# A change to a kernel

A Trainium2 kernel in raw Bass. Each change is traced through the code before it is run; then its result is given, and at the end why.

## The inputs

From the reference program:

~~~python
kernel_name = 'mk_gnn_resnorm_d4_gnn_r32_5cd20b'
~~~

The reference program's inputs, by name, type and shape:

~~~text
x: float32 [3125, 64]
src: int32 [103125]
dst: int32 [103125]
edge_attr_3: float32 [103125, 3]
edge_attr_32: float32 [103125, 32]
L0_gnn_W1: float32 [64, 64]
L0_gnn_a_src1: float32 [4, 16]
L0_gnn_a_dst1: float32 [4, 16]
L0_gnn_b1: float32 [64]
L0_gnn_W2: float32 [64, 64]
L0_gnn_a_src2: float32 [1, 64]
L0_gnn_a_dst2: float32 [1, 64]
L0_gnn_b2: float32 [64]
L1_gnn_q1_w: float32 [64, 64]
L1_gnn_q1_b: float32 [64]
L1_gnn_k1_w: float32 [64, 64]
L1_gnn_k1_b: float32 [64]
L1_gnn_v1_w: float32 [64, 64]
L1_gnn_v1_b: float32 [64]
L1_gnn_e1_w: float32 [32, 64]
L1_gnn_s1_w: float32 [64, 64]
L1_gnn_s1_b: float32 [64]
L1_gnn_q2_w: float32 [64, 64]
L1_gnn_q2_b: float32 [64]
L1_gnn_k2_w: float32 [64, 64]
L1_gnn_k2_b: float32 [64]
L1_gnn_v2_w: float32 [64, 64]
L1_gnn_v2_b: float32 [64]
L1_gnn_e2_w: float32 [32, 64]
L1_gnn_s2_w: float32 [64, 64]
L1_gnn_s2_b: float32 [64]
L1_gnn_skip_w: float32 [128, 64]
L1_gnn_skip_b: float32 [64]
L2_gnn_Wd1: float32 [3, 64]
L2_gnn_bd1: float32 [64]
L2_gnn_g1: float32 [64]
L2_gnn_b1: float32 [64]
L2_gnn_Wd2: float32 [64, 64]
L2_gnn_bd2: float32 [64]
L2_gnn_g2: float32 [64]
L2_gnn_b2: float32 [64]
L2_gnn_W1: float32 [64, 64]
L2_gnn_W2: float32 [64, 64]
L2_gnn_W3: float32 [64, 64]
~~~

## The kernel

This version passes the check below. Parts that the changes do not touch are left out, as marked.

~~~python
import numpy as np
import concourse.bass as bass
from concourse import mybir
from contextlib import ExitStack
N, E, D = 3125, 103125, 64
NP, NT = 125, 25
T = 128
J = 4
W = J * T
G = 102
U = 3
B = 6
assert B % U == 0 and G % B == 0
S = G * W
EP = 2 * S
TILES = EP // T
BIG = 1.0e30
OOB = 1.0e6
EPS = 1e-5
DE = 32
MLP_IN = ["gat1", "gat2"]
KINDS = ["gat1", "gat2", "tc1", "tc2", "pt", "gc1", "gc2"]
CI, CB, CM, CN = 0, 128, 256, 320
CE, CO = CN + NT, CN + NT + 128
CW = CO + 128
def shape_constants():
    c = np.zeros((128, CW), np.float32)
    c[:, CI:CI + 128] = np.eye(128)
    c[:64, CB:CB + 64] = 1
    c[64:, CB + 64:CB + 128] = 1
    for k in range(2):
        c[k::2, CE + 128 * k:CE + 128 * k + 128] = np.eye(128)[k::2]
    f = np.arange(64)
    c[:64, CM:CM + 64] = f[:, None] // 16 == f[None, :] // 16
    c[:NP, CN:CN + NT] = np.arange(N).reshape(NP, NT)
    return c
def build(nc, a):
    f32, bf16, i32 = mybir.dt.float32, mybir.dt.bfloat16, mybir.dt.int32
    ALU, ACT, AX = mybir.AluOpType, mybir.ActivationFunctionType, mybir.AxisListType.X
# ... lines 40 to 42 left out
    def sb(name, shape, dt=f32):
        return ctx.enter_context(nc.sbuf_tensor(name, shape, dt))
    def dram(name, shape, dt=f32):
        return nc.dram_tensor(name, shape, dt, kind="Internal").ap()
    sems = {}
    def sem(name):
        if name not in sems:
            sems[name] = ctx.enter_context(nc.semaphore(name))
        return sems[name]
    def need(eng, name, value):
        if not isinstance(value, int) or value > 0:
            eng.wait_ge(sem(name), value)
    with ctx:
# ... lines 56 to 68 left out
        X = sb("X", [NP, NT, D])
        H = sb("H", [NP, NT, D])
        scratch = [sb(f"scratch{i}", [128, NT, D]) for i in range(3)]
        tmp, SK = [t[0:NP] for t in scratch[0:2]], scratch[2][0:NP]
        TT = sb("TT", [128, NT, 256])
        R = sb("R", [NP, NT, 128])
# ... lines 75 to 110 left out
        M = [sb(f"M{i}", [128, W + 1]) for i in range(U)]
# ... lines 112 to 116 left out
        O = [sb(f"O{i}", [128, 2, J, 128]) for i in range(U)]
        O3 = [o[:, :, :, 0:64] for o in O]
        mg = sb("mg", [128, 3])
        mgb = sb("mgb", [64, 3])
        mw = sb("mw", [64, 6])
        parity = sb("parity", [64, 2])
        ps = [ctx.enter_context(nc.psum_tensor(f"ps{i}", [128, 512], f32)) for i in range(8)]
        pX, pS, pV, pR, pN, pD = ps[0], ps[1], ps[2:5], ps[5], ps[6], ps[7]
        flat = lambda t: t.rearrange("p t c -> p (t c)")
        bc = lambda t: t.unsqueeze(2).to_broadcast([NP, NT, 64])
        class Chain:
            def __init__(self, name):
                self.eng, self.sem, self.n = None, sem(name), 0
            def __call__(self, instruction):
                self.n += 1
                instruction.then_inc(self.sem, 1)
                self.eng.wait_ge(self.sem, self.n)
        node_chain = Chain("vector_chain")
        def dve_chain(dve):
            node_chain.eng = dve
            return node_chain
        MG = G // 2
        LAG = 7
        K = 2 * J
        BATCHES = G // U + 1
        LATE = [m for m in range(G, 2 * (MG - 1) + LAG + 1) if m % 2]
        assert MG % U == 0 and len(LATE) == U and LAG >= 2 * U + 1
        mu = mspread = pR
        mv = pV[2][:, 0:U * K]
        rootT = pV[2][0:U * K, 128:256]
        parts = lambda t: [t[:, :, :].rearrange("p t c -> p (t c)")[:, W * j:W * j + W] for j in range(3)]
        ring = parts(scratch[0]) + parts(scratch[1])
        first = parts(scratch[2])
        second = [t[:, :] for t in ea]
        early = h1T[0:64, :, :].rearrange("p t c -> p (t c)")
        mx = [early[0:7, W * j:W * j + W] for j in range(U)]
        picks = early[0:U * K, U * W:U * W + 64 * U * K]
        msq = sb("msq", [128, W])
        root = sb("root", [128, U * K])
        roots = sb("roots", [U * K, 128])
        def mlp_here(it, m):
            return not isinstance(it, int) or m in LATE or (0 <= m < G and not (m % 2 and m < LAG))
        def mlp_before(kind, it, m):
            m = m // 2 if m < LAG else G - U + LATE.index(m) if m in LATE else m - U
            return G * order(kind) + B * it + m
        def mlp_done(kind, it, m):
            return mlp_before(kind, it, m) + 1
        def mlp_group(it, m):
            return (m - LAG * (m % 2)) // 2
        def mlp_lap(kind, it, b):
            return MG // U * order(kind) + it + b // U
        def batch_before(kind, it, i):
            return BATCHES * order(kind) + B // U * it + i
        def batch_layers(it, i):
            return LATE if i == BATCHES - 1 else [m for m in range(U * i, U * i + U) if mlp_here(it, m)]
        def batch_columns(m):
            return (BATCHES - 1, K * LATE.index(m)) if m in LATE else (m // U, K * (m % U))
        def mlp_load(sp, kind, it, c):
            b = c // 2
            q = b % U
            if b >= U or order(kind) > 0:
                sp.wait_ge(sem("mlp_products"), mlp_done(kind, it, c - 2 * U))
            g = MG * order(kind) + B // 2 * it + b
            sp.dma_start(mx[q][0:6, :], a["ea3"][ds(g, 1), :, :].rearrange("a p j -> p (a j)")) \
                .then_inc(sem(f"mlp_in{q}"), 16)
        def mlp_product(pe, kind, it, m):
            b = mlp_group(it, m)
            if m % 2:
                pe.wait_ge(sem("mlp_gelus"), mlp_done(kind, it, m - LAG))
                w, x = wd2[:, :], first[b % U]
            else:
                pe.wait_ge(sem(f"mlp_in{b % U}"), 16 * (mlp_lap(kind, it, b) + 1))
                w, x = wd1[:, :], mx[b % U]
            need(pe, "mlp_kept", mlp_before(kind, it, m))
            pe.matmul(mu[:, :], w, x, start=True, stop=True).then_inc(sem("mlp_products"), 1)
        def mlp_keep(act, kind, it, m):
            act.wait_ge(sem("mlp_products"), mlp_done(kind, it, m))
            u = ring[m % (2 * U)]
            act.activation(u, mu[:, :], ACT.Identity, bias=pv4[:, 2 if m % 2 else 5:3 if m % 2 else 6]) \
                .then_inc(sem("mlp_kept"), 1)
            act.wait_ge(sem("mlp_kept"), mlp_done(kind, it, m))
            need(act, "mlp_variances", mlp_before(kind, it, m))
            act.activation(msq[:, :], u, ACT.Square).then_inc(sem("mlp_squared"), 1)
        def mlp_variance(pe, kind, it, m):
            i, column = batch_columns(m)
            pe.wait_ge(sem("mlp_squared"), mlp_done(kind, it, m))
            need(pe, "mlp_logged", batch_before(kind, it, i))
            need(pe, "mlp_roots_kept", batch_before(kind, it, i) - (m < G and m % U == 0))
            for j in range(J):
                last = pe.matmul(mv[:, column + 2 * j:column + 2 * j + 2], msq[:, T * j:T * j + T],
                                 bones[:, 0:128:64], start=True, stop=True)
            last.then_inc(sem("mlp_variances"), 1)
        def batch_roots(act, kind, it, i):
            n = batch_before(kind, it, i)
            act.wait_ge(sem("mlp_variances"), mlp_done(kind, it, batch_layers(it, i)[-1]))
            need(act, "mlp_roots_turned", n)
            act.activation(root[:, :], mv, ACT.Ln, bias=epsc[:, :], scale=1.0 / D).then_inc(sem("mlp_logged"), 1)
            act.wait_ge(sem("mlp_logged"), n + 1)
            act.activation(root[:, :], root[:, :], ACT.Exp, scale=-0.5).then_inc(sem("mlp_rooted"), 1)
        def batch_turn(pe, kind, it, i):
            n = batch_before(kind, it, i)
            pe.wait_ge(sem("mlp_rooted"), n + 1)
            need(pe, "mlp_roots_kept", n)
            pe.transpose(rootT, root[:, :], ident).then_inc(sem("mlp_roots_turned"), 1)
        def batch_keep(dve, kind, it, i):
            dve.wait_ge(sem("mlp_roots_turned"), batch_before(kind, it, i) + 1)
            need(dve, "mlp_spread", mlp_before(kind, it, batch_layers(it, i)[0]))
            dve.tensor_copy(roots[:, :], rootT).then_inc(sem("mlp_roots_kept"), 1)
        def mlp_spread(pe, kind, it, m, product):
            i, row = batch_columns(m)
            pe.wait_ge(sem("mlp_roots_kept"), batch_before(kind, it, i) + 1)
            pe.wait_ge(sem("mlp_kept"), mlp_done(kind, it, product))
            need(pe, "mlp_scaled", mlp_before(kind, it, m))
            for j in range(J):
                r = row + 2 * j
                last = pe.matmul(mspread[:, T * j:T * j + T], picks[:, 64 * r:64 * r + 128], roots[:, :],
                                 start=True, stop=True)
            last.then_inc(sem("mlp_spread"), 1)
        def mlp_scale(dve, kind, it, m):
            u = ring[m % (2 * U)]
            dve.wait_ge(sem("mlp_spread"), mlp_done(kind, it, m))
            dve.tensor_tensor(u, u, mspread[:, :], ALU.mult).then_inc(sem("mlp_scaled"), 1)
        def mlp_gelus(act, kind, it, i):
            layers = batch_layers(it, i)
            for m in layers:
                b, k = mlp_group(it, m), m % 2
                act.wait_ge(sem("mlp_scaled"), mlp_done(kind, it, m))
                if k and (b >= U or order(kind) > 0):
                    act.wait_ge(sem(f"mlp_stored{b % U}"), 16 * mlp_lap(kind, it, b))
                act.activation((second if k else first)[b % U], ring[m % (2 * U)], ACT.Gelu,
                               scale=pv4[:, 3 * k:3 * k + 1], bias=pv4[:, 1 + 3 * k:2 + 3 * k]) \
                    .then_inc(sem("mlp_gelus"), 1)
            for m in layers:
                if m % 2:
                    b = mlp_group(it, m)
                    act.wait_ge(sem("mlp_gelus"), mlp_done(kind, it, m))
                    act.dma_start(dist[ds(MG * order(kind) + B // 2 * it + b, 1), :, :]
                                  .rearrange("a p j -> p (a j)"), second[b % U]) \
                        .then_inc(sem(f"mlp_stored{b % U}"), 16)
        def mlp_due(it, m):
            m = m - U - 1
            return m if mlp_here(it, m) else None
        def mlp_step_pe(pe, kind, it, c, place):
            if place == 1 and c > 0 and mlp_here(it, c - 1):
                mlp_variance(pe, kind, it, c - 1)
            if place == 1 and c % U == 1 and c > U:
                batch_turn(pe, kind, it, c // U - 1)
            if place == (c % U == 1) and mlp_due(it, c) is not None:
                mlp_spread(pe, kind, it, mlp_due(it, c), last_layer(it, c - 1))
            if place == 1 and mlp_here(it, c):
                if mlp_due(it, c) is not None:
                    pe.wait_ge(sem("mlp_scaled"), mlp_done(kind, it, mlp_due(it, c)))
                mlp_product(pe, kind, it, c)
        def last_layer(it, m):
            while not mlp_here(it, m):
                m -= 1
            return m
        def mlp_step_act(act, kind, it, c):
            if c % U == 0 and c > U:
                mlp_gelus(act, kind, it, c // U - 2)
            if c % U == 0 and c > 0:
                batch_roots(act, kind, it, c // U - 1)
            if mlp_here(it, c):
                mlp_keep(act, kind, it, c)
        def mlp_step_dve(dve, kind, it, c, place):
            if c % U == 1 and c > U and place == 1:
                batch_keep(dve, kind, it, c // U - 1)
            if place == (c % U == 1) and mlp_due(it, c) is not None:
                mlp_scale(dve, kind, it, mlp_due(it, c))
        def mlp_tail_pe(pe, kind):
            full = G // U - 1
            mlp_variance(pe, kind, 0, G - 1)
            mlp_spread(pe, kind, 0, G - U - 1, G - 1)
            batch_turn(pe, kind, 0, full)
            for m in batch_layers(0, full):
                mlp_spread(pe, kind, 0, m, G - 1)
            pe.wait_ge(sem("mlp_scaled"), mlp_done(kind, 0, G - 1))
            for m in LATE:
                mlp_product(pe, kind, 0, m)
                mlp_variance(pe, kind, 0, m)
            batch_turn(pe, kind, 0, full + 1)
            for m in LATE:
                mlp_spread(pe, kind, 0, m, LATE[-1])
        def mlp_tail_act(act, kind):
            full = G // U - 1
            batch_roots(act, kind, 0, full)
            mlp_gelus(act, kind, 0, full - 1)
            mlp_gelus(act, kind, 0, full)
            for m in LATE:
                mlp_keep(act, kind, 0, m)
            batch_roots(act, kind, 0, full + 1)
            mlp_gelus(act, kind, 0, full + 1)
        def mlp_tail_dve(dve, kind):
            full = G // U - 1
            mlp_scale(dve, kind, 0, G - U - 1)
            for i in (full, full + 1):
                batch_keep(dve, kind, 0, i)
                for m in batch_layers(0, i):
                    mlp_scale(dve, kind, 0, m)
            for q in range(U):
                dve.wait_ge(sem(f"mlp_stored{q}"), 16 * (MG // U) * (order(kind) + 1))
        def order(kind):
            return KINDS.index(kind)
        def base(kind):
            return G * (int(kind[-1]) - 1) if kind.startswith("gc") else G * order(kind)
        def count(kind, it, c):
            return base(kind) + B * it + c + 1
        def lap(it, c):
            return B // U * it + c // U
        def head(kind):
            return 2 * B if kind in MLP_IN else B
        def rows_merged(kind):
            return sum(1 if k.startswith("gc") else 2 for k in KINDS[:order(kind) + 1])
        def nload(kind):
            return 2 if kind.startswith("gc") else 4 if kind.startswith("gat") else 5
        def loads_before(kind):
            return 16 * (G // U) * sum(nload(k) for k in KINDS[:order(kind)])
        def uses(kind, it, c):
            return (G // U) * order(kind) + lap(it, c)
        def walk(eng, step, head=B):
            for c in range(head):
                step(0, c, c == 0, False)
            with eng.Fori(0, (G - B - head) // B) as it:
                for c in range(head, head + B):
                    step(it, c, False, False)
            for c in range(G - B, G):
                step(0, c, False, c == G - 1)
        def pass_sp(sp, kind):
            gc = kind.startswith("gc")
            if not gc:
                sp.wait_ge(sem(f"{kind}_spread"), 16 * 2 * NT)
            def step(it, c, first, last):
                s = c % U
                g = B * it + c
                n = count(kind, it, c)
                if kind in MLP_IN and c % 2 == 0:
                    mlp_load(sp, kind, it, c)
                need(sp, f"{kind}_gathered{s}", 2 * J * 16 * lap(it, c))
                sp.dma_start(ix[s][:, :], a["src_g"][ds(g, 1), :, :].rearrange("a p j -> p (a j)")) \
                    .then_inc(sem(f"indices{s}"), 16)
                loaded = sem(f"loaded{s}")
                if gc:
                    need(sp, "gc_summed", n - U)
                    for h in range(2):
                        sp.dma_start(fl[s][64 * h:64 * h + 64, 0:W],
                                     flags[ds(g, 1), h, 0:W].to_broadcast([64, W])).then_inc(loaded, 16)
                    return
                need(sp, "shifted", n - U)
                need(sp, "values_turned", n - U)
                for h in range(2):
                    sp.dma_start(fl[s][64 * h:64 * h + 64, :], flags[ds(g, 1), h, :].to_broadcast([64, 2 * W])) \
                        .then_inc(loaded, 16)
                sv = spread.rearrange("(c g j p) f -> c g p j f", c=2, g=G, j=J)
                for h in range(2):
                    sp.dma_start(xd[s][:, :, h, :], sv[h, ds(g, 1)].rearrange("a p j f -> p (a j) f")) \
                        .then_inc(loaded, 16)
                if kind in ("tc1", "tc2"):
                    sp.dma_start(ea[s][0:64, :], a["ea32"][ds(g, 1), :, :].rearrange("a p j -> p (a j)")) \
                        .then_inc(loaded, 16)
                if kind == "pt":
                    sp.dma_start(ea[s][:, :], dist[ds(g, 1), :, :].rearrange("a p j -> p (a j)")) \
                        .then_inc(loaded, 16)
            walk(sp, step, head(kind))
        def pass_pool(pool, kind):
            gc = kind.startswith("gc")
            pool.wait_ge(sem("tables_written"), 16 * (order(kind) + 1))
            def step(it, c, first, last):
                s = c % U
                pool.wait_ge(sem(f"indices{s}"), 16 * (uses(kind, it, c) + 1))
                need(pool, "gc_turned" if gc else "values_turned", count(kind, it, c) - U)
                if not isinstance(it, int):
                    pool.nop(nofuse=True)
                for h in range(2):
                    for j in range(J):
                        k = h * J + j
                        src = table3 if gc else table
                        to = Gt[s][:, j, 0, 64 * h:64 * h + 64] if gc else Gt[s][:, j, h, :]
                        pool.indirect_dma_start(out=to, out_offset=None, in_=src[:, :],
                                                in_offset=on_axis0(ix[s][:, k:k + 1])) \
                            .then_inc(sem(f"{kind}_gathered{s}"), 16)
            walk(pool, step, head(kind))
        def pass_pe(pe, kind):
            gat = kind.startswith("gat")
            edge = None if gat else ident if kind == "pt" else we[int(kind == "tc2")]
            ek = 128 if kind == "pt" else 64
            VS = 2 if gat else U
            def turn(out, s, half, signal):
                if edge is not None:
                    pe.matmul(out[:, :], edge[0:ek, :], ea[s][0:ek, :], start=True, stop=False)
                for j in range(J):
                    rows = Gt[s][:, j, :, :].rearrange("p c f -> p (c f)")[:, half:256:2]
                    cols = out[:, T * j:T * j + T]
                    if edge is None:
                        last = pe.transpose(cols, rows, ident)
                    else:
                        last = pe.matmul(cols, rows, ident, start=False, stop=(j == J - 1))
                last.then_inc(sem(signal), 1)
            def turn_targets(it, c):
                s = c % U
                n = count(kind, it, c)
                pe.wait_ge(sem(f"loaded{s}"), loads_before(kind) + 16 * nload(kind) * (lap(it, c) + 1))
                need(pe, "spread_out", n - 1)
                for j in range(J):
                    last = pe.transpose(pX[:, T * j:T * j + T],
                                        xd[s][:, j, :, :].rearrange("p c f -> p (c f)"), ident)
                last.then_inc(sem("targets_turned"), 1)
            def turn_sources(it, c):
                s = c % U
                n = count(kind, it, c)
                pe.wait_ge(sem(f"{kind}_gathered{s}"), 2 * J * 16 * (lap(it, c) + 1))
                need(pe, "combined", n - 1)
                turn(pS, s, 0, "logits_turned")
                need(pe, "weighed", n - VS)
                turn(pV[c % VS], s, 1, "values_turned")
            def score(it, c):
                s = c % U
                n = count(kind, it, c)
                pe.wait_ge(sem("combined"), n)
                need(pe, "arguments", n - 1)
                pe.matmul(pR[:, :], bones8[:, :], sr[:, :], start=True, stop=True).then_inc(sem("scored"), 1)
            def turn_back(it, c):
                s = c % U
                n = count(kind, it, c)
                pe.wait_ge(sem("denominated"), n)
                need(pe, "evacuated", n - 1)
                for j in range(J):
                    out, part = pD[:, T * j:T * j + T], den[s][:, T * j:T * j + T]
                    if gat:
                        pe.matmul(out, part, even, start=True, stop=False)
                        pe.matmul(out, M[s][:, T * j + 1:T * j + T + 1], odd, start=False, stop=True)
                    else:
                        pe.transpose(out, part, ident)
                pe.wait_ge(sem("numerated"), n)
                for j in range(J):
                    last = pe.transpose(pN[:, T * j:T * j + T], num[s][:, T * j:T * j + T], ident)
                last.then_inc(sem("turned_back"), 1)
            def step(it, c, first, last):
                s = c % U
                if not last:
                    turn_targets(it, c + 1)
                if kind in ("tc1", "tc2"):
                    score(it, c)
                if gat:
                    mlp_step_pe(pe, kind, it, c, 0)
                if not last:
                    turn_sources(it, c + 1)
                if not first:
                    turn_back(it, c - 1)
                if gat:
                    mlp_step_pe(pe, kind, it, c, 1)
            turn_targets(0, 0)
            turn_sources(0, 0)
            walk(pe, step, head(kind))
            turn_back(0, G - 1)
            if gat:
                mlp_tail_pe(pe, kind)
        def sum_pe(pe, kind):
            def turn_back(it, c):
                s = c % U
                n = count(kind, it, c)
                pe.wait_ge(sem("gc_summed"), n)
                need(pe, "gc_evacuated", n - 1)
                for j in range(J):
                    last = pe.transpose(pN[:, T * j:T * j + T], num[s][:, T * j:T * j + T], ident)
                last.then_inc(sem("gc_back"), 1)
            def step(it, c, first, last):
                s = c % U
                n = count(kind, it, c)
                pe.wait_ge(sem(f"{kind}_gathered{s}"), 2 * J * 16 * (lap(it, c) + 1))
                need(pe, "gc_summed", n - U)
                for j in range(J):
                    turned = pe.transpose(pV[s][:, T * j:T * j + T], Gt[s][:, j, 0, :], ident)
                turned.then_inc(sem("gc_turned"), 1)
                if not first:
                    turn_back(it, c - 1)
            walk(pe, step)
            turn_back(0, G - 1)
        def merge_states(dve, kind, gc):
            chain = dve_chain(dve)
            if gc:
                dve.wait_ge(sem("gc_summed"), base(kind) + G)
                chain(dve.tensor_copy(mg[:, 1:2], num[U - 1][:, W - 1:W]))
            else:
                dve.wait_ge(sem("numerated"), base(kind) + G)
                dve.wait_ge(sem("denominated"), base(kind) + G)
                chain(dve.tensor_copy(mg[:, 0:1], M[U - 1][:, W:W + 1]))
                chain(dve.tensor_copy(mg[:, 1:2], num[U - 1][:, W - 1:W]))
                chain(dve.tensor_copy(mg[:, 2:3], den[U - 1][:, W - 1:W]))
            dve.sem_inc(sem("last"), 1)
            dve.wait_ge(sem("moved"), 16 * (order(kind) + 1))
            if gc:
                chain(dve.scalar_tensor_tensor(mw[:, 4:5], mgb[:, 1:2], cross[:, 0:1], mg[0:64, 1:2],
                                               ALU.mult, ALU.add))
            else:
                chain(dve.tensor_tensor(mw[:, 0:1], mgb[:, 0:1], crossb[:, :], ALU.add))
                chain(dve.tensor_tensor(mw[:, 1:2], mw[:, 0:1], mg[0:64, 0:1], ALU.max))
                chain(dve.tensor_tensor(mw[:, 2:3], mg[0:64, 0:1], mw[:, 1:2], ALU.subtract))
                chain(dve.tensor_tensor(mw[:, 3:4], mw[:, 0:1], mw[:, 1:2], ALU.subtract))
                dve.sem_inc(sem("merge_arg"), 1)
                dve.wait_ge(sem("merge_exp"), order(kind) + 1)
                chain(dve.tensor_tensor(mgb[:, 1:2], mgb[:, 1:2], mw[:, 3:4], ALU.mult))
                chain(dve.tensor_tensor(mgb[:, 2:3], mgb[:, 2:3], mw[:, 3:4], ALU.mult))
                chain(dve.scalar_tensor_tensor(mw[:, 4:5], mg[0:64, 1:2], mw[:, 2:3], mgb[:, 1:2],
                                               ALU.mult, ALU.add))
                chain(dve.scalar_tensor_tensor(mw[:, 5:6], mg[0:64, 2:3], mw[:, 2:3], mgb[:, 2:3],
                                               ALU.mult, ALU.add))
                if kind.startswith("gat"):
                    chain(dve.tensor_tensor(mw[:, 5:6], mw[:, 5:6], parity[:, 0:1], ALU.mult))
                    chain(dve.scalar_tensor_tensor(mw[:, 5:6], mw[:, 1:2], parity[:, 1:2], mw[:, 5:6],
                                                   ALU.mult, ALU.add))
            dve.sem_inc(sem("merged"), 1)
        def sum_dve(dve, kind):
            def step(it, c, first, last):
                s = c % U
                n = count(kind, it, c)
                dve.wait_ge(sem(f"loaded{s}"), loads_before(kind) + 16 * nload(kind) * (lap(it, c) + 1))
                dve.wait_ge(sem("gc_turned"), n)
                need(dve, "gc_back", n - U)
                need(dve, "gc_summed", n - 1)
                dve.tensor_tensor_scan(num[s][:, :], fl[s][:, 0:W], pV[s][:, :], num[s - 1][:, W - 1:W],
                                       ALU.mult, ALU.add).then_inc(sem("gc_summed"), 1)
            walk(dve, step)
            merge_states(dve, kind, True)
        def pass_dve(dve, kind):
            tc, gat = kind in ("tc1", "tc2"), kind.startswith("gat")
            tc_base = base(kind) - base("tc1")
            logit = pR if tc else sl if gat else sr
            def spread_targets(it, c):
                s = c % U
                n = count(kind, it, c)
                dve.wait_ge(sem("targets_turned"), n)
                dve.wait_ge(sem(f"loaded{s}"), loads_before(kind) + 16 * nload(kind) * (lap(it, c) + 1))
                dve.tensor_tensor_scan(ex[s][:, :], fl[s][:, 0:W], pX[:, :], ex[s - 1][:, W - 1:W],
                                       ALU.mult, ALU.add).then_inc(sem("spread_out"), 1)
            def step(it, c, first, last):
                s = c % U
                n = count(kind, it, c)
                new = fl[s][:, W:2 * W]
                dve.wait_ge(sem("spread_out"), n)
                dve.wait_ge(sem("logits_turned"), n)
                dve.tensor_tensor(sr[:, :], pS[:, :], ex[s][:, :], ALU.mult if tc else ALU.add) \
                    .then_inc(sem("combined"), 1)
                if not last:
                    spread_targets(it, c + 1)
                if gat:
                    dve.wait_ge(sem("combined"), n)
                    dve.scalar_tensor_tensor(sl[:, :], sr[:, :], 0.2, sr[:, :], ALU.mult, ALU.max) \
                        .then_inc(sem("logits"), 1)
                if not first:
                    weigh(it, c - 1)
                if gat:
                    need(dve, "turned_back", n - U)
                dve.tensor_copy(M[s][:, 0:1], M[s - 1][:, W:W + 1]).then_inc(sem("max_carried"), 1)
                if tc:
                    dve.wait_ge(sem("scored"), n - base("tc1"))
                elif gat:
                    dve.wait_ge(sem("logits"), n)
                else:
                    dve.wait_ge(sem("combined"), n)
                dve.tensor_tensor_scan(M[s][:, 1:W + 1], new, logit[:, :], M[s - 1][:, W:W + 1],
                                       ALU.add, ALU.max).then_inc(sem("maxima"), 1)
                if not first:
                    sum_denominators(it, c - 1)
                dve.wait_ge(sem("max_carried"), n)
                dve.wait_ge(sem("maxima"), n)
                need(dve, "exponentiated", n - 1)
                dve.tensor_tensor(arg[:, W:2 * W], logit[:, :], M[s][:, 1:W + 1], ALU.subtract) \
                    .then_inc(sem("arguments"), 1)
                dve.tensor_tensor(arg[:, 0:W], M[s][:, 0:W], new, ALU.add).then_inc(sem("shifted"), 1)
                if gat:
                    mlp_step_dve(dve, kind, it, c, 0)
                if not first:
                    sum_numerators(it, c - 1)
                dve.wait_ge(sem("shifted"), n)
                dve.tensor_tensor(arg[:, 0:W], arg[:, 0:W], M[s][:, 1:W + 1], ALU.subtract) \
                    .then_inc(sem("decays"), 1)
                if gat:
                    mlp_step_dve(dve, kind, it, c, 1)
            def weigh(it, c):
                s = c % U
                n = count(kind, it, c)
                dve.wait_ge(sem("exponentiated"), n)
                dve.wait_ge(sem("values_turned"), n)
                need(dve, "numerated", n - 1)
                values = pV[c % (2 if gat else U)]
                dve.tensor_tensor(pv[:, :], ap[:, W:2 * W], values[:, :], ALU.mult) \
                    .then_inc(sem("weighed"), 1)
            def sum_denominators(it, c):
                s = c % U
                n = count(kind, it, c)
                need(dve, "turned_back", n - U)
                need(dve, "denominated", n - 1)
                dve.tensor_tensor_scan(den[s][:, :], ap[:, 0:W], ap[:, W:2 * W], den[s - 1][:, W - 1:W],
                                       ALU.mult, ALU.add).then_inc(sem("denominated"), 1)
            def sum_numerators(it, c):
                s = c % U
                dve.wait_ge(sem("weighed"), count(kind, it, c))
                dve.tensor_tensor_scan(num[s][:, :], ap[:, 0:W], pv[:, :], num[s - 1][:, W - 1:W],
                                       ALU.mult, ALU.add).then_inc(sem("numerated"), 1)
            spread_targets(0, 0)
            walk(dve, step, head(kind))
            for part in (weigh, sum_denominators, sum_numerators):
                part(0, G - 1)
            merge_states(dve, kind, False)
            if gat:
                mlp_tail_dve(dve, kind)
        def pass_act(act, kind):
            gc, gat = kind.startswith("gc"), kind.startswith("gat")
            w = 64 if gc else 128
            to = (ends3 if gc else ends).rearrange("(c g j p) f -> c g p j f", c=2, g=G, j=J)
            def exponentiate(it, c):
                s = c % U
                n = count(kind, it, c)
                act.wait_ge(sem("arguments"), n)
                act.wait_ge(sem("decays"), n)
                need(act, "denominated", n - 1)
                need(act, "numerated", n - 1)
                act.activation(ap[:, :], arg[:, :], ACT.Exp).then_inc(sem("exponentiated"), 1)
            def evacuate(it, c):
                s = c % U
                n = count(kind, it, c)
                act.wait_ge(sem("gc_back" if gc else "turned_back"), n)
                need(act, f"stored{s}", 32 * uses(kind, it, c))
                o = sem("gc_evacuated" if gc else "evacuated")
                for k, bank in enumerate([pN] if gc else [pN, pD]):
                    kept = act.activation(O[s][:, :, :, 64 * k:64 * k + 64],
                                          bank[:, :].rearrange("p (j c f) -> p c j f", j=J, c=2), ACT.Copy)
                kept.then_inc(o, 1)
                act.wait_ge(o, n)
                for h in range(2):
                    act.dma_start(to[h, ds(B * it + c, 1)].rearrange("a p j f -> p (a j) f"), O[s][:, h, :, 0:w]) \
                        .then_inc(sem(f"stored{s}"), 16)
            def step(it, c, first, last):
                s = c % U
                if gc:
                    evacuate(it, c)
                    return
                exponentiate(it, c)
                if not first:
                    evacuate(it, c - 1)
                if gat:
                    mlp_step_act(act, kind, it, c)
            walk(act, step, head(kind))
            if not gc:
                evacuate(0, G - 1)
                act.wait_ge(sem("merge_arg"), order(kind) + 1)
                act.activation(mw[:, 2:4], mw[:, 2:4], ACT.Exp).then_inc(sem("merge_exp"), 1)
            if gat:
                mlp_tail_act(act, kind)
        def merge_sp(sp, kind):
            gc = kind.startswith("gc")
            sp.wait_ge(sem("last"), order(kind) + 1)
            sp.dma_start(mgb[:, :], mg[64:128, :]).then_inc(sem("moved"), 16)
            sp.wait_ge(sem("merged"), order(kind) + 1)
            for s in range(U):
                sp.wait_ge(sem(f"stored{s}"), 32 * (G // U) * (order(kind) + 1))
            if gc:
                sp.dma_start(ends3[S - 1, :].rearrange("(f a) -> f a", a=1), mw[:, 4:5]) \
                    .then_inc(sem("row_merged"), 16)
            else:
                for h in range(2):
                    sp.dma_start(ends[S - 1, 64 * h:64 * h + 64].rearrange("(f a) -> f a", a=1),
                                 mw[:, 4 + h:5 + h]).then_inc(sem("row_merged"), 16)
        def take_pool(pool, kind):
            gc = kind.startswith("gc")
            pool.wait_ge(sem("row_merged"), 16 * rows_merged(kind))
            for t in range(NT):
                pool.indirect_dma_start(out=R3[:, t, :] if gc else R[:, t, :], out_offset=None,
                                        in_=(ends3 if gc else ends)[:, :],
                                        in_offset=on_axis0(idx_end[:, t:t + 1])) \
                    .then_inc(sem("taken"), 16)
        def scatter_pool(pool, kind):
            pool.wait_ge(sem("tabled"), NT * (order(kind) + 1))
            for t in range(NT):
                for ix_ in (idx_a, idx_b):
                    pool.indirect_dma_start(out=spread[:, :], out_offset=on_axis0(ix_[:, t:t + 1]),
                                            in_=TT[0:NP, t, 128:192], in_offset=None,
                                            bounds_check=EP - 1, oob_is_err=False) \
                        .then_inc(sem(f"{kind}_spread"), 16)
        def tables_sp(sp, kind):
            sp.wait_ge(sem("tabled"), NT * (order(kind) + 1))
            sp.dma_start(table.rearrange("(p t) c -> p t c", t=NT), TT[0:NP, :, 0:128]) \
                .then_inc(sem("tables_written"), 16)
        SOFT = KINDS[:5]
        NORMS = ["gat2", "tc2", "pt", "gc2"]
        CH = [(i, min(4, NT - i)) for i in range(0, NT, 4)]
        def turns_before(kind, tag):
            done = [(k, g) for k in SOFT for g in (("x", "h2") if k == "tc2" else ("x",))]
            return len(CH) * done.index((kind, tag))
        def turn_nodes_pe(pe, kind, x, tag):
            b = turns_before(kind, tag)
            for k, (t0, m) in enumerate(CH):
                if k >= 2:
                    pe.wait_ge(sem("nodes_kept"), b + k - 1)
                for i in range(m):
                    last = pe.transpose(ps[7 * (k % 2)][0:64, NP * i:NP * i + NP], x[:, t0 + i, :], ident[0:NP, 0:NP])
                last.then_inc(sem("nodes_turned"), 1)
        def turn_nodes_act(act, kind, to, tag):
            b = turns_before(kind, tag)
            for k, (t0, m) in enumerate(CH):
                act.wait_ge(sem("nodes_turned"), b + k + 1)
                act.activation(to[0:64, t0:t0 + m, :],
                               ps[7 * (k % 2)][0:64, 0:NP * m].rearrange("p (t n) -> p t n", n=NP), ACT.Copy) \
                    .then_inc(sem("nodes_kept"), 1)
        def tables_pe(pe, kind, x, to):
            pe.wait_ge(sem(f"{kind}_features"), 1)
            turn_nodes_pe(pe, kind, x, "x")
            pe.wait_ge(sem("nodes_kept"), turns_before(kind, "x") + len(CH))
            w = wc[kind]
            for t in range(NT):
                if t >= 2:
                    pe.wait_ge(sem("tabled"), NT * order(kind) + t - 1)
                pe.matmul(ps[5 + t % 2][0:NP, 0:w.shape[1]], to[:, t, :], w[:, :], start=True, stop=True) \
                    .then_inc(sem("multiplied"), 1)
        def tables_dve(dve, kind):
            w = wc[kind].shape[1]
            for t in range(NT):
                dve.wait_ge(sem("multiplied"), NT * order(kind) + t + 1)
                out = ps[5 + t % 2][0:NP, :]
                dve.tensor_copy(TT[0:NP, t, 0:128].rearrange("p (f h) -> p h f", h=2),
                                out[:, 0:128].rearrange("p (h f) -> p h f", h=2))
                dve.tensor_copy(TT[0:NP, t, 128:w], out[:, 128:w]).then_inc(sem("tabled"), 1)
        def layer_norm(c, dve, kind, x):
            c(dve.tensor_reduce(st1[0][:, :], x[:, :, :], AX, ALU.add))
            c(dve.tensor_scalar(st1[0][:, :], st1[0][:, :], -1.0 / D, None, ALU.mult))
            c(dve.tensor_tensor(x[:, :, :], x[:, :, :], bc(st1[0][:, :]), ALU.add))
            c(dve.tensor_tensor(tmp[0][:, :, :], x[:, :, :], x[:, :, :], ALU.mult))
            c(dve.tensor_reduce(st1[0][:, :], tmp[0][:, :, :], AX, ALU.add))
            c(dve.tensor_scalar(st1[0][:, :], st1[0][:, :], 1.0 / D, EPS, ALU.mult, ALU.add))
            dve.sem_inc(sem("variances"), 1)
            dve.wait_ge(sem("deviations"), NORMS.index(kind) + 1)
            c(dve.reciprocal(st1[1][:, :], st1[1][:, :]))
            c(dve.tensor_tensor(x[:, :, :], x[:, :, :], bc(st1[1][:, :]), ALU.mult))
        def sqrt_act(act, kind, tag):
            if tag == "std":
                act.wait_ge(sem("variances"), NORMS.index(kind) + 1)
            else:
                act.wait_ge(sem("squared_norms"), 1)
            act.activation(st1[1][:, :], st1[0][:, :], ACT.Sqrt) \
                .then_inc(sem("deviations" if tag == "std" else "norms"), 1)
        def divide(c, dve, kind, out):
            dve.wait_ge(sem("taken"), 16 * NT * (order(kind) + 1))
            c(dve.reciprocal(out[:, :, :], R[:, :, 64:128]))
            c(dve.tensor_tensor(out[:, :, :], out[:, :, :], R[:, :, 0:64], ALU.mult))
            c(dve.tensor_tensor(out[:, :, :], out[:, :, :], bc(has[:, :]), ALU.mult))
# ... lines 762 to 847 left out
        def post_act(act, kind):
            if kind.startswith("gat"):
                act.wait_ge(sem("loop_args"), order(kind) + 1)
                for t in (tmp[0], SK):
# ... lines 852 to 861 left out
        def post_pe(pe, kind):
            if kind != "tc2":
                return
            pe.wait_ge(sem("h2_ready"), 1)
            turn_nodes_pe(pe, kind, H, "h2")
            pe.wait_ge(sem("nodes_kept"), turns_before(kind, "h2") + len(CH))
            for t in range(NT):
                if t >= 2:
                    pe.wait_ge(sem("skip_added"), t - 1)
                out = ps[5 + t % 2][0:NP, 0:64]
                pe.matmul(out, h1T[0:64, t, :], skw[0:64, 0, :], start=True, stop=False)
                pe.matmul(out, xT[:, t, :], skw[:, 1, :], start=False, stop=True).then_inc(sem("skipped"), 1)
        node_in = {"gat1": (X, xT), "gat2": (H, xT), "tc1": (X, xT), "tc2": (H, h1T), "pt": (X, xT)}
        DI = TT[:, :, :].rearrange("p t c -> p (t c)").bitcast(i32)
# ... lines 876 to 878 left out
        ZC = 3072
# ... lines 880 to 884 left out
            def load(dst, src, name="setup_loaded"):
                n[0] += 16
                sp.dma_start(dst, src).then_inc(sem(name), 16)
# ... lines 888 to 937 left out
        LOADS = 5 + 1 + 1 + 2 + 1 + 4 + 2 * (8 + 2 + 1) + 3 + 3 + 2 * (1 + 1 + 1 + 4 + 1)
        bd2row = sb("bd2row", [1, 128])
        ecol = sb("ecol", [1, 1])
        def setup_pool(pool):
            pool.wait_ge(sem("tile_index"), 1)
            for t in range(NT):
                pool.indirect_dma_start(out=rows_i[:, t, :], out_offset=None, in_=a["dst_rows"][:, :],
                                        in_offset=on_axis0(idx_t[:, t:t + 1])).then_inc(sem("rows_in"), 16)
        def setup_pe(pe):
            pe.wait_ge(sem("amat_made"), 1)
            for k in range(2):
                pe.matmul(ps[6][0:64, 192 * k:192 * k + 192], wT[:, k, :], amat[:, k, :], start=True, stop=True) \
                    .then_inc(sem("gat_weights"), 1)
            pe.matmul(ps[7][:, 0:1], bd2row[:, :], cst[0:1, CI:CI + 1], start=True, stop=True) \
                .then_inc(sem("bd2_turned"), 1)
        def setup_dve(dve):
# ... lines 954 to 990 left out
            for k in range(2):
                dve.wait_ge(sem("gat_weights"), 2)
                c(dve.tensor_copy(wc[f"gat{k + 1}"][0:64, :], ps[6][0:64, 192 * k:192 * k + 192]))
            dve.wait_ge(sem("bd2_turned"), 1)
            c(dve.tensor_copy(pv4[:, 2:3], ps[7][:, 0:1]))
# ... lines 996 to 1032 left out
            c(dve.tensor_copy(idx_end[:, :], t1[:, :]))
            def place(out, value, keep):
                c(dve.tensor_tensor(keep, keep, has[:, :], ALU.mult))
                c(dve.tensor_scalar(value, value, -OOB, None, ALU.add))
                c(dve.tensor_tensor(value, value, keep, ALU.mult))
                c(dve.tensor_scalar(value, value, OOB, None, ALU.add))
                c(dve.tensor_copy(out[:, :], value))
            c(dve.tensor_copy(t1[:, :], starts[:, :]))
            c(dve.tensor_scalar(t2[:, :], starts[:, :], float(S), None, ALU.is_lt))
            place(idx_a, t1[:, :], t2[:, :])
            c(dve.tensor_scalar(t1[:, :], endsn[:, :], -1.0, float(3 * S), ALU.mult, ALU.add))
            c(dve.tensor_scalar(t2[:, :], endsn[:, :], float(S), None, ALU.is_gt))
            place(idx_b, t1[:, :], t2[:, :])
            dve.sem_inc(sem("gat1_features"), 2)
        def setup_act(act):
            act.wait_ge(sem("degrees"), 1)
            act.activation(dinv[:, :], st1[0][:, :], ACT.Sqrt).then_inc(sem("degree_root"), 1)
# ... lines 1050 to 1069 left out
        def _(pool):
            setup_pool(pool)
            pool.wait_ge(sem("gat1_features"), 2)
            pool.wait_ge(sem("spread_zero"), 16 * (EP * 64 // 128 // (2 * W)))
            for kind in KINDS:
                if kind in SOFT:
                    scatter_pool(pool, kind)
                pass_pool(pool, kind)
                take_pool(pool, kind)
        @block.tensor
        def _(pe):
            setup_pe(pe)
            for kind in KINDS:
                if kind in SOFT:
                    tables_pe(pe, kind, *node_in[kind])
                (pass_pe if kind in SOFT else sum_pe)(pe, kind)
                post_pe(pe, kind)
        @block.vector
        def _(dve):
            setup_dve(dve)
            for kind in KINDS:
                if kind in SOFT:
                    tables_dve(dve, kind)
                (pass_dve if kind in SOFT else sum_dve)(dve, kind)
                post_dve(dve, kind)
        @block.scalar
        def _(act):
            setup_act(act)
            for kind in KINDS:
                if kind in SOFT:
                    turn_nodes_act(act, kind, node_in[kind][1], "x")
                pass_act(act, kind)
                post_act(act, kind)
WEIGHTS = (["L0_gnn_" + w for w in ("a_src1", "a_dst1", "b1", "a_src2", "a_dst2", "b2")]
# ... lines 1104 to 1106 left out
def lay_out(inputs):
    f = {k: np.asarray(v) for k, v in inputs.items()}
    def streams(v, pad):
        v = np.concatenate([v, np.full((EP - E,) + v.shape[1:], pad, v.dtype)])
        return np.stack([v[:S], v[S:][::-1]])
    src = streams(f["src"], 0).reshape(2, G, J, T)
    dst = np.concatenate([f["dst"], np.full(EP - E, N, f["dst"].dtype)])
    both = streams(f["dst"], N)
    arrays = {
        "x": f["x"],
        "consts": shape_constants(),
        "src_g": np.ascontiguousarray(src.transpose(1, 3, 0, 2).reshape(G, T, 2 * J)),
        "dst_s": np.ascontiguousarray(np.concatenate([np.full((2, 1), -1, both.dtype), both], 1)),
        "dst_rows": dst.reshape(TILES, T),
        "heads": np.ascontiguousarray(dst[::T]),
# ... lines 1122 to 1131 left out
def kernel(**inputs):
# ... lines 1133 to 1137 left out
    for name, v in arrays.items():
        feeds[f"in_{name}"] = v
        a[name] = nc.dram_tensor(f"in_{name}", v.shape, mybir.dt.from_np(v.dtype), kind="ExternalInput").ap()
    a["out"] = nc.dram_tensor("out_0", (N, D), mybir.dt.float32, kind="ExternalOutput").ap()
# ... lines 1142 to 1145 left out
~~~

## The check

Each version is built for the chip and then run in the instruction-level simulator with its race detector on. The run must end, and the outputs must be finite and agree with the reference within bounds. A version can fail by a data race, a semaphore race, a deadlock, NaN or inf, wrong values, a read of memory that it has not written, or a refusal by the build. The simulator fills memory that was never written with NaN and refuses most reads of bytes that still belong to an earlier tile.

## Change 1, to the kernel above

~~~diff
--- before.py
+++ after.py
@@ -155,7 +155,7 @@
         root = sb("root", [128, U * K])
         roots = sb("roots", [U * K, 128])
         def mlp_here(it, m):
-            return not isinstance(it, int) or m in LATE or (0 <= m < G and not (m % 2 and m < LAG))
+            return m >= 0 and (not isinstance(it, int) or m in LATE or (m < G and not (m % 2 and m < LAG)))
         def mlp_before(kind, it, m):
             m = m // 2 if m < LAG else G - U + LATE.index(m) if m in LATE else m - U
             return G * order(kind) + B * it + m
@@ -206,12 +206,13 @@
                 last = pe.matmul(mv[:, column + 2 * j:column + 2 * j + 2], msq[:, T * j:T * j + T],
                                  bones[:, 0:128:64], start=True, stop=True)
             last.then_inc(sem("mlp_variances"), 1)
-        def batch_roots(act, kind, it, i):
+        def batch_logs(act, kind, it, i):
             n = batch_before(kind, it, i)
             act.wait_ge(sem("mlp_variances"), mlp_done(kind, it, batch_layers(it, i)[-1]))
             need(act, "mlp_roots_turned", n)
             act.activation(root[:, :], mv, ACT.Ln, bias=epsc[:, :], scale=1.0 / D).then_inc(sem("mlp_logged"), 1)
-            act.wait_ge(sem("mlp_logged"), n + 1)
+        def batch_roots(act, kind, it, i):
+            act.wait_ge(sem("mlp_logged"), batch_before(kind, it, i) + 1)
             act.activation(root[:, :], root[:, :], ACT.Exp, scale=-0.5).then_inc(sem("mlp_rooted"), 1)
         def batch_turn(pe, kind, it, i):
             n = batch_before(kind, it, i)
@@ -253,36 +254,38 @@
                     act.dma_start(dist[ds(MG * order(kind) + B // 2 * it + b, 1), :, :]
                                   .rearrange("a p j -> p (a j)"), second[b % U]) \
                         .then_inc(sem(f"mlp_stored{b % U}"), 16)
-        def mlp_due(it, m):
-            m = m - U - 1
+        def spread_at(it, c, place):
+            m = c - 5 if c % U == 2 and place == 0 else c - 4 if c % U == 2 or (c % U == 0 and place == 0) else -1
             return m if mlp_here(it, m) else None
-        def mlp_step_pe(pe, kind, it, c, place):
-            if place == 1 and c > 0 and mlp_here(it, c - 1):
-                mlp_variance(pe, kind, it, c - 1)
-            if place == 1 and c % U == 1 and c > U:
-                batch_turn(pe, kind, it, c // U - 1)
-            if place == (c % U == 1) and mlp_due(it, c) is not None:
-                mlp_spread(pe, kind, it, mlp_due(it, c), last_layer(it, c - 1))
-            if place == 1 and mlp_here(it, c):
-                if mlp_due(it, c) is not None:
-                    pe.wait_ge(sem("mlp_scaled"), mlp_done(kind, it, mlp_due(it, c)))
-                mlp_product(pe, kind, it, c)
         def last_layer(it, m):
             while not mlp_here(it, m):
                 m -= 1
             return m
-        def mlp_step_act(act, kind, it, c):
-            if c % U == 0 and c > U:
+        def mlp_step_pe(pe, kind, it, c, place):
+            if place == 1 and c > 0 and mlp_here(it, c - 1):
+                mlp_variance(pe, kind, it, c - 1)
+            if spread_at(it, c, place) is not None:
+                mlp_spread(pe, kind, it, spread_at(it, c, place), last_layer(it, c - 1))
+            if place == 1 and mlp_here(it, c):
+                if c >= LAG:
+                    m = last_layer(it, c - 5 if c % U == 1 else c - 4)
+                    pe.wait_ge(sem("mlp_scaled"), mlp_done(kind, it, m))
+                mlp_product(pe, kind, it, c)
+        def mlp_step_act(act, kind, it, c, place):
+            if c % U == 0 and c > U and place == 0:
                 mlp_gelus(act, kind, it, c // U - 2)
-            if c % U == 0 and c > 0:
+            if c % U == 0 and c > 0 and place == 1:
+                batch_logs(act, kind, it, c // U - 1)
+            if mlp_here(it, c) and place == 1:
+                mlp_keep(act, kind, it, c)
+            if c % U == 0 and c > 0 and place == 1:
                 batch_roots(act, kind, it, c // U - 1)
-            if mlp_here(it, c):
-                mlp_keep(act, kind, it, c)
         def mlp_step_dve(dve, kind, it, c, place):
-            if c % U == 1 and c > U and place == 1:
+            if c % U == 2 and c > U and place == 0:
                 batch_keep(dve, kind, it, c // U - 1)
-            if place == (c % U == 1) and mlp_due(it, c) is not None:
-                mlp_scale(dve, kind, it, mlp_due(it, c))
+            m = c - 5 if (c % U, place) in ((0, 0), (2, 1)) else c - 4 if (c % U, place) == (0, 1) else -1
+            if mlp_here(it, m):
+                mlp_scale(dve, kind, it, m)
         def mlp_tail_pe(pe, kind):
             full = G // U - 1
             mlp_variance(pe, kind, 0, G - 1)
@@ -299,11 +302,13 @@
                 mlp_spread(pe, kind, 0, m, LATE[-1])
         def mlp_tail_act(act, kind):
             full = G // U - 1
+            batch_logs(act, kind, 0, full)
             batch_roots(act, kind, 0, full)
             mlp_gelus(act, kind, 0, full - 1)
             mlp_gelus(act, kind, 0, full)
             for m in LATE:
                 mlp_keep(act, kind, 0, m)
+            batch_logs(act, kind, 0, full + 1)
             batch_roots(act, kind, 0, full + 1)
             mlp_gelus(act, kind, 0, full + 1)
         def mlp_tail_dve(dve, kind):
@@ -452,20 +457,23 @@
                 last.then_inc(sem("turned_back"), 1)
             def step(it, c, first, last):
                 s = c % U
-                if not last:
-                    turn_targets(it, c + 1)
                 if kind in ("tc1", "tc2"):
                     score(it, c)
+                if gat and c % U == 2 and c > U:
+                    batch_turn(pe, kind, it, c // U - 1)
+                if not last:
+                    turn_sources(it, c + 1)
+                if c + 2 < G:
+                    turn_targets(it, c + 2)
                 if gat:
                     mlp_step_pe(pe, kind, it, c, 0)
-                if not last:
-                    turn_sources(it, c + 1)
                 if not first:
                     turn_back(it, c - 1)
                 if gat:
                     mlp_step_pe(pe, kind, it, c, 1)
             turn_targets(0, 0)
             turn_sources(0, 0)
+            turn_targets(0, 1)
             walk(pe, step, head(kind))
             turn_back(0, G - 1)
             if gat:
@@ -565,6 +573,8 @@
                 if not first:
                     weigh(it, c - 1)
                 if gat:
+                    mlp_step_dve(dve, kind, it, c, 0)
+                if gat:
                     need(dve, "turned_back", n - U)
                 dve.tensor_copy(M[s][:, 0:1], M[s - 1][:, W:W + 1]).then_inc(sem("max_carried"), 1)
                 if tc:
@@ -584,14 +594,12 @@
                     .then_inc(sem("arguments"), 1)
                 dve.tensor_tensor(arg[:, 0:W], M[s][:, 0:W], new, ALU.add).then_inc(sem("shifted"), 1)
                 if gat:
-                    mlp_step_dve(dve, kind, it, c, 0)
+                    mlp_step_dve(dve, kind, it, c, 1)
                 if not first:
                     sum_numerators(it, c - 1)
                 dve.wait_ge(sem("shifted"), n)
                 dve.tensor_tensor(arg[:, 0:W], arg[:, 0:W], M[s][:, 1:W + 1], ALU.subtract) \
                     .then_inc(sem("decays"), 1)
-                if gat:
-                    mlp_step_dve(dve, kind, it, c, 1)
             def weigh(it, c):
                 s = c % U
                 n = count(kind, it, c)
@@ -615,6 +623,8 @@
                                        ALU.mult, ALU.add).then_inc(sem("numerated"), 1)
             spread_targets(0, 0)
             walk(dve, step, head(kind))
+            if gat:
+                mlp_scale(dve, kind, 0, G - U - 2)
             for part in (weigh, sum_denominators, sum_numerators):
                 part(0, G - 1)
             merge_states(dve, kind, False)
@@ -652,10 +662,12 @@
                     evacuate(it, c)
                     return
                 exponentiate(it, c)
+                if gat:
+                    mlp_step_act(act, kind, it, c, 0)
                 if not first:
                     evacuate(it, c - 1)
                 if gat:
-                    mlp_step_act(act, kind, it, c)
+                    mlp_step_act(act, kind, it, c, 1)
             walk(act, step, head(kind))
             if not gc:
                 evacuate(0, G - 1)
~~~

### Trace

1. The hunks, in order.
 - `mlp_here`: now false for negative m with a loop variable.
 - `batch_roots` is split into `batch_logs` (Ln: reads `mv` in ps[4], writes `root`, increments mlp_logged) and `batch_roots` (Exp, increments mlp_rooted).
 - `spread_at` replaces `mlp_due`; PE, ACT and DVE steps are rescheduled (pR, ps[4], `root`, `roots`, ring).
 - ACT tail: calls both halves.
 - PE `step`: `batch_turn` first, then `turn_sources(c+1)`, `turn_targets(c+2)`; prologue adds `turn_targets(0, 1)` (pX, `xd`).
 - DVE `step`: place 0 goes behind `weigh`, place 1 before `sum_numerators`; `mlp_scale(G-U-2)` is added after the walk.
 - ACT `step`: place 0 behind `exponentiate`, place 1 behind `evacuate`.

2. Can target turning two chunks ahead hang or overwrite pX? `turn_targets(c+2)` has "need(pe, "spread_out", n - 1)", that is the scan of c+1. DVE issues that scan in step c, after combined(c), and it needs targets_turned(c+1), which PE gave in step c-1. The prologue turn of chunk 1 waits for the scan of chunk 0, issued before the DVE walk. The load of c+2 waits for shifted(c-1) and values_turned(c-1), both earlier. At c=99 the last turn is chunk 101; c=100 and 101 are stopped by `c + 2 < G`. In the loop, c=17 gives chunk 19, and `lap` gives 2·it+6, correct for the next trip. So 102 turns are made, each gated.

3. Is `xd` or `fl` refilled too soon? Load c+3 waits values_turned(c). PE issued `turn_targets(c)` in step c-2 and those sources in step c-1. The Trainium skill, on TensorE, states that matmuls start and complete in program order, so values_turned covers the target reads. `fl` is also held by shifted. This applies to tc1, tc2 and pt too; `score(c)` needs only combined(c) and arguments(c-1). Closed.

4. Layer list. Present: 0, 2, 4, 6, then 7 to 101, then 103, 105, 107. `mlp_before`: 0,2,4,6→0,1,2,3; 7→4; 101→98; late 99 to 101. Spreads on PE: c=5 place 0 m=0, place 1 m=1 (absent); c=6 place 0 m=2; c=8 m=3 (absent), 4; c=9 m=5 (absent); c=11 m=6, 7; c=12 m=8. Scales on DVE: c=5 place 1 m=0; c=6 place 0 m=1 (absent), place 1 m=2; c=9 place 0 m=4; c=11 place 1 m=6; c=12 place 0 m=7, place 1 m=8. Both orders match the counters. For negative m the new `mlp_here` returns false; loop values begin at 12, so m is at least 7.

5. pR holds both products and spreads. A spread waits mlp_kept of `last_layer(c-1)`, the latest product, and mlp_scaled of all earlier layers. A product at c≥7 waits scaled: c=7→layer 2, c=8→4, c=9→`last_layer(5)`=4, c=11→7, c=12→8, c=13→8. Each is the last spread issued.

6. Product(6) has c<LAG, so the mlp_scaled wait that `mlp_due(6)`=2 used to give is gone, although spread(2) is in pR from step 6 place 0. Can it overwrite pR before scale(2) reads? Between them PE runs `turn_back(5)`, which has "pe.wait_ge(sem("numerated"), n)" for chunk 5. DVE step 6 issues place 1, scale(2), before `sum_numerators(5)`. The Trainium skill gives VectorE a strict FIFO, and its page on VectorE says the next op does not start until the pipe has emptied. So the increment of numerated comes after the read of pR by scale(2). The access is ordered, though indirectly. Products 0, 2 and 4 follow no spread in the pass.

7. Is there a cycle around product(8)? It waits scaled(4), issued only in DVE step 9 place 0. DVE step 9 first needs logits_turned(9), targets_turned(10) and exponentiated(8). PE step 8 issues `turn_sources(9)` and `turn_targets(10)` before place 1, and ACT exponentiates 8 as the first act of its step 8, from DVE step 8 decays. Spread(4) precedes product(8). No cycle. The general case, c=3k+2 waiting on scale(3k-2) in DVE step 3k+3, has the same shape.

8. Middle trip, c=12, 13, 14.
 - ACT 12: exponentiate(12) needs decays(12), which DVE issues after scale(8); scale(8) needs spread(8) at PE 12 place 0, which needs kept(11) from ACT 11 and scaled(7) from DVE 12 place 0. Product(11) waits scaled(7) likewise, so kept(11) follows it.
 - ACT 12 place 0: gelus of batch 2 wait scaled(6..8), already implied. Place 1: logs of batch 3 wait variance(11), PE 12 place 1 before product(12). Then keep(12), then Exp.
 - PE 13: product(13) needs gelu(6), done at ACT 12; variance(12) needs logged of batch 3.
 - PE 14: batch_turn(3) needs rooted(3) from ACT 12. DVE 14 place 0 keeps it; spread(9) at place 0 reads `roots`; scale(9) at DVE place 1. The sources and targets ahead of spread(9) need only weighed(13) and spread_out(15), both before place 0. All progress.

9. ps[4] bank: Ln by ACT, `rootT` copy by DVE, PE writes. Variance(12), first of batch 4, waits only keeps through batch 2, but turn(3) comes later on PE, so no copy of batch 3 can be running. Variance(13), after turn(3), waits mlp_roots_kept of batch 3. Ln(4) waits variances through 14, so it follows the copy. Turn(3) waits rooted(3), after Ln(3). In batch 1 the only layer is 4, which is not a first layer, so the full wait applies; keep(0) is at DVE 5 place 0, before variance(4) at PE 5 place 1. Ordered.

10. SBUF reuse. `root`: Ln(i) needs mlp_roots_turned n_i; Exp waits mlp_logged. `roots`: the keep of i waits mlp_spread of earlier batches; the last such spread is in PE step 3i+3, before DVE step 3i+5. Ring: keep(12) writes slot 0 after gelu(6) in the same ACT step. `first`: gelu(2b+6) waits for its own spread, at PE step 2b+10 or later, after product(2b+7) has read the slot; PE order covers that.

11. The end. c=101 spreads 96 and 97 and scales 96. Product(101) waits scaled(97), supplied by the added `mlp_scale(dve, kind, 0, G - U - 2)` before DVE waits on chunk 101. The PE tail spreads 98 with kept(101); the DVE tail scales 98. ACT finishes its merge Exp, then logs batch 33; turn(33), keep(33), scales 99 to 101 and the gelus follow, then the late batch. DVE is not held by the tail before merge_arg, so ACT gets it. Counts: mlp_spread and mlp_scaled reach 102 per pass, and batches 35.

12. Weighing: no operand, shape or allocation is new. Every new order closes by a printed wait. The left-out setup and post code is not touched. The riskiest access is product(6) over pR, closed by the numerated wait in `turn_back(5)` and DVE order; it would fail only if in-order DVE completion were not credited, yet `tables_dve` signals two copies by the second alone. The forecast is a pass.

Verdict before the run: it passes the check (chance of passing: 84 in 100).

### Result

The version passed the check.

## Why change 1 passed

A near version deadlocked:

~~~text
DeadlockException: Deadlock detected!
simulate(): machine quiescent with 12 timeline(s) still parked — deadlock:
  Core 0: DVE waits for ACT, ACT waits for PE, PE waits for DVE.
  The program has branches, so an instruction said to be still to come may never run.
  Core 0: DVE is stuck at I-14238 (TensorTensor, kernel.py:526): merge_exp (Sem213) is 0 and must be >= 1. ACT I-18196 (Activation, kernel.py:674) would add 1, but comes 8 instructions after I-18184, where ACT is stuck; 4 more instructions would add to it.
[cut]
~~~

From that version to this one:

~~~diff
--- before.py
+++ after.py
@@ -314,6 +314,5 @@
         def mlp_tail_dve(dve, kind):
             full = G // U - 1
-            for m in (G - U - 2, G - U - 1):
-                mlp_scale(dve, kind, 0, m)
+            mlp_scale(dve, kind, 0, G - U - 1)
             for i in (full, full + 1):
                 batch_keep(dve, kind, 0, i)
@@ -625,4 +624,6 @@
             spread_targets(0, 0)
             walk(dve, step, head(kind))
+            if gat:
+                mlp_scale(dve, kind, 0, G - U - 2)
             for part in (weigh, sum_denominators, sum_numerators):
                 part(0, G - 1)
~~~

The delicate place is the end of the pass. In `mlp_step_pe`, product 101 waits `mlp_scaled` for `last_layer(it, c - 5 if c % U == 1 else c - 4)`, which is layer 97. The regular DVE schedule scales 97 in step 102, which the walk does not have; step 101 scales only 96. The line that supplies it is `mlp_scale(dve, kind, 0, G - U - 2)`, placed after the walk and before `merge_states`. Its spread is already issued, by PE in step 101.

In the near version that call stood in `mlp_tail_dve`, behind `merge_states`. The message has DVE parked on `merge_exp`, value 0, inside the merge, and names the ring: DVE waits for ACT, ACT for PE, PE for DVE. ACT issues the merge `Exp` only after its walk, where `mlp_keep` of 101 needs product 101. PE holds that product for scale 97, which DVE would reach only after the merge. The printed part of the message gives the place where ACT is stuck only by number, and PE's not at all; that these two are `mlp_keep` of 101 and product 101 follows from the code, which gives exactly this ring.

The deciding rule comes from the code: each engine runs its own stream in order, so a signal must not stand behind a wait that depends on it. Layer 98 may stay in the tail, since its spread follows product 101.

The trace in hindsight. The forecast was right. Step 11 decided it, by placing scale 97 ahead of the merge.
Step 6 is false by omission: "the next op does not start until the pipe has emptied". The Trainium skill adds that an op not held starts earlier, so only the strict FIFO is left to support that order.
Step 8: "need only weighed(13) and spread_out(15)". `turn_sources` of 15 also needs `combined` of 14 and the gathers, and `turn_targets` of 16 its load.
Step 11: "before DVE waits on chunk 101". Step 101 already waits on that chunk; the call precedes `weigh` of 101.
Step 12: "Every new order closes by a printed wait". Product 6 also rests on DVE order.
The pass settles product 6 for the simulator only; the chip is not run.

To carry over. When a software pipeline gains a step of delay, find the last trip's signal that now falls past the loop, and check that the drain issues it before any wait that depends on the stalled engine.
